# A change to a kernel

A Trainium2 kernel in raw Bass. Each change is traced through the code before it is run; then its result is given, and at the end why.

## The inputs

From the reference program:

~~~python
kernel_name = 'mk_seq_preln_d1_jaxref_r4_7b5705'
_drawn_inputs = setup_inputs
def setup_inputs(seed: int=0):
    np.random.seed(seed)
    _w = jnp.asarray
    def _L0_attn_setup():
        import jax, jax.numpy as jnp
        import numpy as np
        D_MODEL = 512
        N_HEADS = 32
        N_KV_HEADS = 8
        D_K = D_MODEL // N_HEADS
        REPS = N_HEADS // N_KV_HEADS
        B, S = (2, 512)
        key = jax.random.key(seed)
        ks = jax.random.split(key, 6)
        sd = 1.0 / np.sqrt(D_MODEL)
        return {'x': jax.random.normal(ks[0], (B, S, D_MODEL), jnp.float32), 'Wq': jax.random.normal(ks[1], (D_MODEL, N_HEADS * D_K), jnp.float32) * sd, 'bq': jnp.zeros((N_HEADS * D_K,), jnp.float32), 'Wk': jax.random.normal(ks[2], (D_MODEL, N_KV_HEADS * D_K), jnp.float32) * sd, 'bk': jnp.zeros((N_KV_HEADS * D_K,), jnp.float32), 'Wv': jax.random.normal(ks[3], (D_MODEL, N_KV_HEADS * D_K), jnp.float32) * sd, 'bv': jnp.zeros((N_KV_HEADS * D_K,), jnp.float32), 'Wo': jax.random.normal(ks[4], (N_HEADS * D_K, D_MODEL), jnp.float32) * sd, 'bo': jnp.zeros((D_MODEL,), jnp.float32)}
    _L0_attn_in = _L0_attn_setup()
    def _L0_ffn_setup():
        import jax, jax.numpy as jnp
        import numpy as np
        NUM_EXPERTS_PER_TOK = 2
        key = jax.random.key(seed)
        k1, k2, k3, k4 = jax.random.split(key, 4)
        B, S, D, O, E = (4, 512, 512, 512, 8)
        x = jax.random.normal(k1, (B, S, D), dtype=jnp.float32)
        gate_w = jax.random.normal(k2, (E, D), dtype=jnp.float32) * (1.0 / np.sqrt(D))
        expert_w = jax.random.normal(k3, (E, O, D), dtype=jnp.float32) * (1.0 / np.sqrt(D))
        expert_b = jax.random.normal(k4, (E, O), dtype=jnp.float32) * 0.01
        return {'x': x, 'gate_w': gate_w, 'expert_w': expert_w, 'expert_b': expert_b}
    _L0_ffn_in = _L0_ffn_setup()
    _d = {'L0_attn_x': _L0_attn_in['x'], 'L0_attn_Wq': _L0_attn_in['Wq'], 'L0_attn_bq': _L0_attn_in['bq'], 'L0_attn_Wk': _L0_attn_in['Wk'], 'L0_attn_bk': _L0_attn_in['bk'], 'L0_attn_Wv': _L0_attn_in['Wv'], 'L0_attn_bv': _L0_attn_in['bv'], 'L0_attn_Wo': _L0_attn_in['Wo'], 'L0_attn_bo': _L0_attn_in['bo'], 'L0_ffn_gate_w': _L0_ffn_in['gate_w'], 'L0_ffn_expert_w': _L0_ffn_in['expert_w'], 'L0_ffn_expert_b': _L0_ffn_in['expert_b']}
    _x0 = _d['L0_attn_x']
    _d['L0_attn_x'] = jax.random.normal(jax.random.fold_in(jax.random.key(seed), 1), (1, 2048, 512), dtype=_x0.dtype)
    del _x0
    return _d
def setup_inputs(seed=0):
    import zlib
    import numpy as np
    out = dict(_drawn_inputs(seed))
    spreads = {'L0_attn_bq': (0.0, 0.312),
     'L0_attn_bk': (0.0, 0.8),
     'L0_attn_bv': (0.0, 0.1),
     'L0_attn_bo': (0.0, 0.1)}
    factors = {'L0_ffn_expert_b': 8.0}
    for name, (base, spread) in spreads.items():
        noise = np.random.default_rng([zlib.crc32(name.encode()), seed]).standard_normal(out[name].shape)
        drawn = base * np.exp(spread * noise) if base else spread * noise
        out[name] = jnp.asarray(drawn.astype(out[name].dtype))
    for name, factor in factors.items():
        out[name] = (out[name] * factor).astype(out[name].dtype)
    return out
~~~

## The kernel

This version passes the check below. Parts that the changes do not touch are left out, as marked.

~~~python
from contextlib import ExitStack
import concourse.bass as bass
from concourse import mybir
ALU = mybir.AluOpType
ACT = mybir.ActivationFunctionType
AX = mybir.AxisListType
F32 = mybir.dt.float32
BF16 = mybir.dt.bfloat16
U32 = mybir.dt.uint32
F32R = mybir.dt.float32r
P = 128
EPS = 1e-5
def preln_attention_moe(nc, x, Wq, bq, Wk, bk, Wv, bv, Wo, bo, gate_w, expert_w, expert_b, out):
    _, T, D = x.shape
    E = gate_w.shape[1]
    KVD = Wk.shape[1]
    DK = 16
    G = KVD // DK
    REP = D // KVD
    KD = D // P
# ... lines 21 to 23 left out
    NKT = T // P
# ... lines 25 to 27 left out
    Q_PART = [0, 1, 2, 0, 1, 0]
    K_PART = [0, 0, 0, 1, 1, 2]
    NTERM = len(Q_PART)
    CROW = NTERM * DK
# ... lines 32 to 35 left out
    UNITS = NKT * REP
    SBANKS = [0, 1, 7]
    RING = [("score", u) for u in range(UNITS)]
    RING.insert(REP * 2 + 3, ("outputs", 0))
# ... lines 40 to 45 stand in the diff
    x_t = x.rearrange("a (n p) d -> p (a n) d", p=P)
    out_t = out.rearrange("a (n p) d -> p (a n) d", p=P)
    with ExitStack() as ctx:
        def sb(name, shape, dt=F32):
            return ctx.enter_context(nc.sbuf_tensor(name, shape, dt))
        def sem(name):
# ... lines 52 to 58 stand in the diff
        be_sb = sb("be_sb", [P, D])
        ident = sb("ident", [P, P])
# ... lines 61 to 66 stand in the diff
        rstd = sb("rstd", [P, TT])
        mv2 = sb("mv2", [P, NKT, 2])
        std2 = sb("std2", [P, NKT])
        rstd2 = sb("rstd2", [P, NKT])
# ... lines 71 to 74 left out
        negmax = sb("negmax", [REP * TT, P])
        shift = sb("shift", [REP * TT, 3, P], BF16)
# ... lines 77 to 91 stand in the diff
            made = []
            for turn in turns:
                with ExitStack() as stack:
                    made.append([stack.enter_context(nc.sbuf_tensor(name, shape, dt)) for name, shape, dt in turn])
            return made
# ... lines 97 to 105 stand in the diff
             ("arena_p", [P, 8192], F32),
# ... lines 107 to 119 stand in the diff
        xn = arena_p[:, 0:2048].rearrange("p (n d) -> p n d", d=D)
        xT = arena_p[:, 2048:4096].rearrange("p (k s) -> p k s", k=KD)
        wq_sb = arena_p[:, 4096:6144].rearrange("p (k n) -> p k n", k=KD)
        wk_sb = arena_p[:, 6144:6656].rearrange("p (k n) -> p k n", k=KD)
        wv_sb = arena_p[:, 6656:7168].rearrange("p (k n) -> p k n", k=KD)
# ... lines 125 to 131 left out
        x_ready = sem("x_ready")
        wa_dma = sem("wa_dma")
# ... lines 134 to 140 stand in the diff
        xn_ready = sem("xn_ready")
        t_full = sem("t_full")
# ... lines 143 to 177 left out
        we_split = sem("we_split")
        wlo_ready = sem("wlo_ready")
        elo_ready = sem("elo_ready")
        at_full = sem("at_full")
        at_hi = sem("at_hi")
        at_evac = sem("at_evac")
# ... lines 184 to 190 stand in the diff
        xt_full = sem("xt_full")
# ... lines 192 to 210 stand in the diff
        block = ctx.enter_context(nc.Block())
        @block.gpsimd
        def _(pool):
            pool.memset(ident[:, :], 0.0).then_inc(pool_step, 1)
# ... lines 215 to 232 stand in the diff
            pool.memset(k_st[CROW:SROW, 1:G, :], 1.0).then_inc(ones_ready, 1)
            pool.wait_ge(ones_ready, 2)
            pool.wait_ge(v_evac, 1 + NC)
            with pool.Fori(0, G) as g:
                pool.wait_ge(pv_done, PRING // REP + NKT * NC * g)
                pool.tensor_copy(v_cur[:, :, 0:DK], v_all[:, :, bass.ds(g * DK, DK)]).then_inc(v_ready, 1)
            pool.wait_ge(wc_dma, 16 * (4 + E))
            pool.wait_ge(s_full, UNITS * N)
            for c in range(NC):
                pool.dma_start(x2_all[:, c * TT:(c + 1) * TT, :], x_t[:, c * TT:(c + 1) * TT, :]).then_inc(xr_dma, 16)
                pool.wait_ge(xr_dma, 16 * (c + 1))
# ... lines 244 to 249 stand in the diff
                if c == 1:
                    sp.wait_ge(x_dma[0], 16)
                    sp.sem_inc(x_ready, 1)
                sp.dma_start(x_all[:, c * TT:(c + 1) * TT, :], x_t[:, c * TT:(c + 1) * TT, :]).then_inc(x_dma[c], 16)
            for c in range(1, NC):
                sp.wait_ge(x_dma[c], 16)
                sp.sem_inc(x_ready, 1)
            def wait_first(s, value):
                sp.wait_ge(s, value)
                sp.sem_inc(sp_passed, 1)
# ... lines 260 to 267 left out
            def load_keys(groups, done):
                for t in range(NTERM):
                    src = k_parts[K_PART[t]].rearrange("(g d) s -> d g s", d=DK)
                    sp.dma_start(k_st[t * DK:(t + 1) * DK, groups, :], src[:, groups, :]).then_inc(done, 16)
            def load_queries(j):
                g, qc, slot = j // NC, j % NC, j % SLOTS
                for t in range(NTERM):
                    src = q_parts[Q_PART[t]].rearrange("(f d) s -> d f s", d=DK)
# ... lines 276 to 311 left out
            def load_heads(c):
                src = heads_out[bass.ds(c, 1)].squeeze(0)
                sp.dma_start(at[:, bass.ds((c + 1) % 2, 1), :, :].squeeze(1),
                             src[:, :, 1:G + 1, :].rearrange("p t g f -> p t (g f)")).then_inc(at_dma, 16)
            sp.wait_ge(o_dma, 1 + 16 * (N - 2))
            sp.wait_ge(v_ready, G)
# ... lines 318 to 322 left out
            sp.wait_ge(o_dma, 1 + 16 * (N + 1))
            sp.wait_ge(at_dma, 16)
            load_heads(1)
            with sp.Fori(2, NC) as c:
# ... lines 327 to 334 stand in the diff
        def _(act):
            for s, n in ((t_evac, 2), (proj_evac, 5), (p_ready, 3)):
                act.sem_inc(s, n)
# ... lines 338 to 344 left out
            act.wait_ge(consts, 1)
# ... lines 346 to 377 left out
            with act.Fori(0, N) as i:
                for u in range(UNITS):
# ... lines 380 to 384 left out
                    act.activation(probs[:, u % PRING, :], bank[:, ring_bank(("score", u)), :],
                                   ACT.Exp, scale=SCALE).then_inc(p_ready, 1)
            copy_outputs(N)
            def hi(dst, src):
                return act.activation(dst, src, ACT.Copy)
            def expert_hi(e, dst):
                hi(dst, we_raw[:, bass.ds(e, 1), :, :].squeeze(1)).then_inc(we_split, 1)
            def attention_hi(c):
                for t in range(TT):
                    act.wait_ge(at_full, TT * c + t + 1)
                    hi(atT_hi[:, t % 2, :, :],
                       bank[:, 2 + t % 2, :].rearrange("p (k s) -> p k s", k=KD)).then_inc(at_hi, 1)
            act.wait_ge(pv_done, PRING // REP + NKT * N)
# ... lines 398 to 420 stand in the diff
            pe.wait_ge(consts, 4)
            def transpose_tile(n, src, ready, t):
                pe.wait_ge(ready, n[0])
                pe.wait_ge(t_evac, n[1])
                for k in range(KD):
                    mm = pe.transpose(bank[:, 6 + t % 2, k * P:(k + 1) * P], src[:, t, k * P:(k + 1) * P], ident[:, :])
                mm.then_inc(t_full, 1)
            with pe.Fori(0, NC) as c:
# ... lines 429 to 432 left out
                for u in range(5):
                    pe.wait_ge(proj_evac, 5 * c + u + 1)
                    for k in range(KD):
                        w = wk_sb[:, k, :] if u == 0 else wq_sb[:, k, (u - 1) * P:u * P]
                        mm = pe.matmul(bank[:, u, :], w, xT[:, k, :], start=(k == 0), stop=(k == KD - 1))
                    mm.then_inc(proj_full, 1)
                pe.wait_ge(v_evac, c + 1)
                for t in range(TT):
                    for k in range(KD):
                        mm = pe.matmul(bank[:, 5, t * KVD:(t + 1) * KVD], xT[:, k, t * P:(t + 1) * P],
                                       wv_sb[:, k, :], start=(k == 0), stop=(k == KD - 1))
                mm.then_inc(v_full, 1)
            def max_unit(j, m):
# ... lines 446 to 448 left out
                for q in range(2):
                    mm = pe.matmul(bank[:, 2 + 2 * (m % 2) + q, :], q_flat[0:CROW, bass.ds(qo, P)],
# ... lines 451 to 473 left out
            def value_product(i, kt):
                pe.wait_ge(p_ready, len(SBANKS) + UNITS * i + REP * (kt + 1))
                for h in range(REP):
                    mm = pe.matmul(bank[32 * h:32 * h + 32, 6, :], v_cur[:, kt, :],
# ... lines 478 to 480 left out
            def output_transpose(i):
# ... lines 482 to 486 left out
                for t in range(TT):
                    mm = pe.transpose(bank[:, B_OUT, t * P:(t + 1) * P], o_acc[:, t * P:(t + 1) * P], ident[:, :])
# ... lines 489 to 540 left out
            def product(out_, lhs, rhs, first=True, last=True):
                terms = [(lhs[0], rhs[0]), (lhs[1], rhs[0]), (lhs[0], rhs[1])]
                for q, (a, w) in enumerate(terms):
                    for k in range(KD):
                        mm = pe.matmul(out_, a(k), w(k), start=(q == 0 and k == 0), stop=(q == 2 and k == KD - 1))
                return mm
# ... lines 547 to 550 left out
            def transpose_attention(n, t, half):
                pe.wait_ge(at_evac, n + 1)
                for k in range(KD):
                    mm = pe.transpose(bank[:, 2 + t % 2, k * P:(k + 1) * P], at[:, half, t, k * P:(k + 1) * P], ident[:, :])
                mm.then_inc(at_full, 1)
            def attention_chunk(c, half, last):
                for t in range(TT):
                    if t < TT - 1:
                        transpose_attention(c * TT + t + 1, t + 1, half)
                    elif not last:
                        pe.wait_ge(at_dma, 16 * (c + 2))
                        transpose_attention(c * TT + TT, 0, 1 - half)
                    pe.wait_ge(at_evac, 2 + TT * c + t + 1)
                    pe.wait_ge(x2_ready, TT * c + t + 1)
                    product(bank[:, 4 + t % 2, :],
                            [lambda k: atT_hi[:, t % 2, k, :], lambda k: atT_lo[:, t % 2, k, :]],
                            [lambda k: wo_hi[:, k, :], lambda k: wo_lo[:, k, :]]).then_inc(wo_full, 1)
            pe.wait_ge(at_dma, 16)
# ... lines 569 to 629 stand in the diff
                    n[0] += 1
                    ins.then_inc(s, 1)
                    dve.wait_ge(s, base + n[0])
                    dve.sem_inc(dve_passed, 1)
                return link
            STEPS_N, STEPS_S = TT * 2 + 1, 5 * 2
            def normalise_chunk(c):
                link = chain(step_n, STEPS_N * c)
                dve.wait_ge(x_ready, c + 1)
                for t in range(TT):
                    link(dve.bn_stats(stats[:, t, :], x_all[:, bass.ds(c * TT + t, 1), :].squeeze(1)))
                for t in range(TT):
                    link(dve.bn_aggr(mv[:, t, :], stats[:, t, :]))
# ... lines 643 to 650 left out
            def split_chunk(c):
                link = chain(step_s, STEPS_S * c)
                for u in range(5):
                    dve.wait_ge(hi_ready, 5 * c + u + 1)
                    link(dve.tensor_tensor(qf[:, u, :], qf[:, u, :], parts[:, u, 0, :], ALU.subtract))
                    link(dve.tensor_copy(parts[:, u, 1, :], qf[:, u, :]))
                    dve.tensor_tensor(parts[:, u, 2, :], qf[:, u, :], parts[:, u, 1, :],
                                      ALU.subtract).then_inc(parts_ready, 1)
                dve.wait_ge(v_full, c + 1)
                dve.tensor_tensor(v_all[:, bass.ds(c * TT, TT), :], bank[:, 5, :].rearrange("p (t n) -> p t n", t=TT),
                                  bv_sb[:, :, :], ALU.add).then_inc(v_evac, 1)
            normalise_chunk(0)
            with dve.Fori(0, NC - 1) as c:
                normalise_chunk(c + 1)
                split_chunk(c)
            split_chunk(NC - 1)
# ... lines 667 to 673 stand in the diff
                               AX.X).then_inc(m_done, 1)
            def combine_max(j):
                dve.wait_ge(m_done, 2 + MUNITS * (j + 1))
                dve.reduce_max(max_q[:, :], max_kc[:, :].rearrange("p (r c) -> p r c", c=2),
                               AX.X).then_inc(maxq_ready, 1)
            def make_shift(j, part):
                base = 3 * j
                if part == 0:
                    dve.wait_ge(mT_full, j + 1)
                    dve.wait_ge(shift_dma, 1 + 48 * j)
                    dve.tensor_scalar(negmax[:, :], bank[0:REP * TT, B_MAX, 0:P], -1.0, None,
                                      ALU.mult).then_inc(neg_ready, 1)
# ... lines 686 to 732 left out
            def expert_lo(e, e_hi):
                dve.wait_ge(we_split, e + 1)
                dve.tensor_tensor(we_lo[:, bass.ds(e, 1), :, :].squeeze(1), we_raw[:, bass.ds(e, 1), :, :].squeeze(1), e_hi,
                                  ALU.subtract).then_inc(elo_ready, 1)
            def attention_lo(n, t):
                dve.wait_ge(at_hi, n + 1)
                dve.tensor_tensor(atT_lo[:, t % 2, :, :], bank[:, 2 + t % 2, :].rearrange("p (k s) -> p k s", k=KD),
                                  atT_hi[:, t % 2, :, :], ALU.subtract).then_inc(at_evac, 1)
            STEPS_C = TT * 2 + 1
            def attention_chunk(c, last):
                base = STEPS_C * c
                def passed(step):
                    dve.wait_ge(step_c, base + step)
                    dve.sem_inc(dve_passed, 1)
                for t in range(TT):
                    if not (last and t == TT - 1):
                        attention_lo(c * TT + t + 1, t + 1)
                    tile = x2_all[:, bass.ds(c * TT + t, 1), :].squeeze(1)
                    dve.wait_ge(wo_full, TT * c + t + 1)
# ... lines 752 to 758 stand in the diff
                    dve.wait_ge(x2_ready, 2 + TT * c + t + 1)
                    dve.sem_inc(dve_passed, 1)
# ... lines 761 to 764 left out
                dve.tensor_copy(mv2[:, bass.ds(c * TT, TT), :], mv[:, :, :]).then_inc(step_c, 1)
                passed(2 * TT + 1)
                dve.sem_inc(mv2_ready, 1)
            attention_lo(0, 0)
            with dve.Fori(0, NC - 1) as c:
# ... lines 770 to 772 left out
            dve.reciprocal(rstd2[:, :], std2[:, :]).then_inc(step_c, 1)
            dve.wait_ge(step_c, STEPS_C * NC + 1)
            def normalise_tile(n, b):
# ... lines 776 to 836 stand in the diff
    import numpy as np
    import concourse.bacc as bacc
# ... lines 839 to 841 left out
    for name in _INS:
# ... lines 843 to 845 left out
        if name == "L0_ffn_gate_w":
            a = a.T
        if name in ("L0_attn_bq", "L0_attn_bk"):
            a = a.reshape(-1, P).T
# ... lines 850 to 856 left out
~~~

## The check

Each version is built for the chip and then run in the instruction-level simulator with its race detector on. The run must end, and the outputs must be finite and agree with the reference within bounds. A version can fail by a data race, a semaphore race, a deadlock, NaN or inf, wrong values, a read of memory that it has not written, or a refusal by the build. The simulator fills memory that was never written with NaN and refuses most reads of bytes that still belong to an earlier tile. The race detector takes semaphore waits and drains, with what follows from them, as order. Queue order serves between TensorE's matmuls and transposes, except in the row-tile case below; on another engine it does not order a compute instruction's write after an earlier compute instruction's read, whatever the distance. It also counts as data races, when nothing orders them, two engines on one PSUM bank and 32-partition quadrant, reads included; two matmuls from different row tiles of one tiling mode into one bank and quadrant; and two Pool instructions in which different Q7 cores both read or both write the same 16 partitions, the cores being counted from each operand's start partition. A wait on an engine's compute instruction covers its earlier compute instructions. Most reads of SBUF or PSUM bytes last written under another tensor's name are refused, padding included.

## Change 1, to the kernel above

~~~diff
--- before.py
+++ after.py
@@ -40,6 +40,10 @@
     RING.insert(REP * 5 + 4, ("maxima", 0))
     assert len(RING) % len(SBANKS) == 0
     MUNITS = REP * TT * NKC // 2
+    NS = 2 * T // P + E - 1
+    SR = 4
+    slots_x = nc.dram_tensor("slots_x", [NS * P, D], F32).ap()
+    slots_y = nc.dram_tensor("slots_y", [NS * P, D], F32).ap()
     q_parts = nc.dram_tensor("q_parts", [3, D, T], BF16).ap()
     k_parts = nc.dram_tensor("k_parts", [3, KVD, T], BF16).ap()
     heads_out = nc.dram_tensor("heads_out", [NC, P, TT, G + 1, REP * DK], F32).ap()
@@ -52,7 +56,6 @@
             return ctx.enter_context(nc.semaphore(name))
         bank = ctx.enter_context(nc.psum_tensor("bank", [P, 8, CH], F32))
         v_cur = sb("v_cur", [P, NKT, 2 * DK])
-        wo_hi = sb("wo_hi", [P, KD, D], F32R)
         wg_sb = sb("wg_sb", [P, KD, E])
         wg_hi = sb("wg_hi", [P, KD, E], F32R)
         wg_lo = sb("wg_lo", [P, KD, E], F32R)
@@ -61,6 +64,13 @@
         bq_sb = sb("bq_sb", [P, KD])
         bk_sb = sb("bk_sb", [P, 1])
         bo_sb = sb("bo_sb", [P, D])
+        ones = sb("ones", [P, P])
+        before = sb("before", [P, P])
+        before_tile = sb("before_tile", [P, NKT + 1, E])
+        upto = sb("upto", [P, E, E])
+        rev = sb("rev", [P, NKT, E])
+        steps128 = sb("steps128", [P, E, NKT])
+        slot_no = sb("slot_no", [1, NS, E])
         stats = sb("stats", [P, TT, 6])
         mv = sb("mv", [P, TT, 2])
         std = sb("std", [P, TT])
@@ -77,15 +87,10 @@
         o_acc = sb("o_acc", [P, CH])
         o_rec = sb("o_rec", [P, TT, REP, 1])
         o_norm = sb("o_norm", [P, TT, REP, DK])
-        iota_f = sb("iota_f", [P, E])
-        xn2 = sb("xn2", [P, 2, D])
-        logits = sb("logits", [P, 2, E])
-        top = sb("top", [P, 2, 8])
-        top_i = sb("top_i", [P, 2, 8], U32)
-        top_f = sb("top_f", [P, 2, 2])
-        g_exp = sb("g_exp", [P, 2, 3])
-        g_w = sb("g_w", [P, 2, 2])
-        g_tmp = sb("g_tmp", [P, 2, E])
+        gates = sb("gates", [P, NKT, E])
+        g_w = sb("g_w", [P, 2, NKT, 1])
+        slot_i = sb("slot_i", [P, 2, NKT], U32)
+        expert_i = sb("expert_i", [1, NS], U32)
         g_pad = sb("g_pad", [P, 2, P])
         g_padT = sb("g_padT", [P, 2, P])
         def in_turn(*turns):
@@ -97,9 +102,29 @@
         with nc.sbuf_tensor("we_raw", [P, E, KD, D], F32) as we_raw:
             pass
         we_lo = sb("we_lo", [P, E, KD, D], F32R)
-        with nc.sbuf_tensor("wo_raw", [P, KD, D], F32) as wo_raw:
-            pass
-        wo_lo = sb("wo_lo", [P, KD, D], F32R)
+        ((wo_raw, wo_hi), (wo_lo,), (xn2, logits, logits2, pick, first, second, chosen, top, g_exp, totals, counts,
+                                     tiles_of, grid, grid8, slot_f, expert_cmp, expert_f)) = in_turn(
+            [("wo_raw", [P, KD, D], F32), ("wo_hi", [P, KD, D], F32R)],
+            [("wo_lo", [P, KD, D], F32R)],
+            [("xn2", [P, SR, D], F32),
+             ("logits", [P, NKT, E], F32),
+             ("logits2", [P, NKT, E], F32),
+             ("pick", [P, NKT, E], F32),
+             ("first", [P, NKT, E], F32),
+             ("second", [P, NKT, E], F32),
+             ("chosen", [P, NKT + 1, E], F32),
+             ("top", [P, 4, NKT, 1], F32),
+             ("g_exp", [P, 3, NKT, 1], F32),
+             ("totals", [P, P], F32),
+             ("counts", [P, E], F32),
+             ("tiles_of", [P, 3, E], F32),
+             ("grid", [P, E, NKT], F32),
+             ("grid8", [P, E, E], F32),
+             ("slot_f", [P, 2, NKT], F32),
+             ("expert_cmp", [1, NS, E], F32),
+             ("expert_f", [1, NS], F32)])
+        xs = sb("xs", [P, SR, D])
+        ys = sb("ys", [P, SR, D])
         (arena_q, arena_k, arena_p, v_all), = in_turn(
             [("arena_q", [P, 8192], F32),
              ("arena_k", [P, 8192], F32),
@@ -107,13 +132,10 @@
              ("v_all", [P, NKT, KVD], F32)])
         x2_all = sb("x2_all", [P, NKT, D])
         EA = 6
-        we_hi_a = sb("we_hi_a", [P, EA, KD, D], F32R)
-        (atT_hi, atT_lo, at), (we_hi_b, x2T_hi, x2T_lo) = in_turn(
-            [("atT_hi", [P, 2, KD, P], F32R), ("atT_lo", [P, 2, KD, P], F32R),
+        (_, atT_hi, atT_lo, at), (we_hi, x2T_hi, x2T_lo) = in_turn(
+            [("we_hi_early", [P, EA, KD, D], F32R), ("atT_hi", [P, 2, KD, P], F32R), ("atT_lo", [P, 2, KD, P], F32R),
              ("at", [P, 2, TT, D], F32)],
-            [("we_hi_b", [P, E - EA, KD, D], F32R), ("x2T_hi", [P, 2, KD, P], F32R), ("x2T_lo", [P, 2, KD, P], F32R)])
-        def we_hi(e):
-            return we_hi_a[:, e, :, :] if e < EA else we_hi_b[:, e - EA, :, :]
+            [("we_hi", [P, E, KD, D], F32R), ("x2T_hi", [P, 2, KD, P], F32R), ("x2T_lo", [P, 2, KD, P], F32R)])
         x_all = arena_q[:, 0:8192].rearrange("p (n d) -> p n d", d=D)
         qf = arena_k[:, 1792:4352].rearrange("p (u s) -> p u s", u=5)
         parts = arena_k[:, 4352:8192].bitcast(BF16).rearrange("p (u a s) -> p u a s", u=5, a=3)
@@ -134,7 +156,7 @@
         wc_dma = sem("wc_dma")
         consts = sem("consts")
         ident_ready = sem("ident_ready")
-        iota_ready = sem("iota_ready")
+        eye_ready = sem("eye_ready")
         pool_step = sem("pool_step")
         mv_ready = sem("mv_ready")
         std_ready = sem("std_ready")
@@ -184,7 +206,6 @@
         wo_full = sem("wo_full")
         x2_ready = sem("x2_ready")
         step_c = sem("step_c")
-        step_g = sem("step_g")
         mv2_ready = sem("mv2_ready")
         std2_ready = sem("std2_ready")
         xn2_ready = sem("xn2_ready")
@@ -192,19 +213,32 @@
         xt_hi = sem("xt_hi")
         xt_evac = sem("xt_evac")
         gl_full = sem("gl_full")
-        gl_evac = sem("gl_evac")
+        step_g = sem("step_g")
         gd_ready = sem("gd_ready")
         ge_ready = sem("ge_ready")
+        chosen_ready = sem("chosen_ready")
+        tot_full = sem("tot_full")
+        tot_ready = sem("tot_ready")
+        rank_full = sem("rank_full")
+        slots_ready = sem("slots_ready")
+        expert_ready = sem("expert_ready")
+        zero_dma = sem("zero_dma")
+        sc_dma = [sem(f"sc_dma{b}") for b in range(SR)]
         gw_ready = sem("gw_ready")
         gT_full = sem("gT_full")
         gT_evac = sem("gT_evac")
+        bias_full = sem("bias_full")
+        bias_done = sem("bias_done")
+        xs_dma = [sem(f"xs_dma{b}") for b in range(SR)]
         y_full = sem("y_full")
-        y_done = sem("y_done")
+        y_evac = sem("y_evac")
+        ys_dma = [sem(f"ys_dma{b}") for b in range(SR)]
+        yt_dma = [sem(f"yt_dma{b}") for b in range(SR)]
+        sum1 = sem("sum1")
+        sum2 = sem("sum2")
         out_dma = sem("out_dma")
         sp_passed = sem("sp_passed")
         dve_passed = sem("dve_passed")
-        YU = E + 1
-        YR = 3
         def ring_bank(entry):
             return SBANKS[RING.index(entry) % len(SBANKS)]
         B_OUT, B_MAX = ring_bank(("outputs", 0)), ring_bank(("maxima", 0))
@@ -215,18 +249,36 @@
             pool.wait_ge(pool_step, 1)
             pool.affine_select(out=ident[:, :], in_=ident[:, :], compare_op=ALU.not_equal, fill=1.0,
                                base=0, pattern=[[-1, P]], channel_multiplier=1).then_inc(ident_ready, 1)
-            pool.iota(iota_f[:, :], [[1, E]], base=0, channel_multiplier=0,
-                      allow_small_or_imprecise_dtypes=True).then_inc(iota_ready, 1)
+            pool.memset(ones[:, :], 1.0).then_inc(pool_step, 1)
+            pool.memset(before[:, :], 1.0).then_inc(pool_step, 1)
+            pool.memset(upto[:, :, :], 1.0).then_inc(pool_step, 1)
+            pool.wait_ge(pool_step, 4)
+            pool.affine_select(out=before[:, :], in_=before[:, :], compare_op=ALU.is_gt, fill=0.0,
+                               base=0, pattern=[[1, P]], channel_multiplier=-1).then_inc(pool_step, 1)
+            pool.affine_select(out=upto[:, :, :], in_=upto[:, :, :], compare_op=ALU.is_ge, fill=0.0,
+                               base=0, pattern=[[1, E], [-1, E]], channel_multiplier=0).then_inc(pool_step, 1)
+            pool.iota(rev[:, :, :], [[0, NKT], [-1, E]], base=E, channel_multiplier=0,
+                      allow_small_or_imprecise_dtypes=True).then_inc(pool_step, 1)
+            pool.iota(steps128[:, :, :], [[0, E], [P, NKT]], base=0, channel_multiplier=0,
+                      allow_small_or_imprecise_dtypes=True).then_inc(pool_step, 1)
+            pool.iota(slot_no[:, :, :], [[1, NS], [0, E]], base=0, channel_multiplier=0,
+                      allow_small_or_imprecise_dtypes=True).then_inc(pool_step, 1)
+            pool.wait_ge(eye_ready, 1)
+            pool.affine_select(out=before_tile[:, :, :], in_=before_tile[:, :, :], compare_op=ALU.is_gt, fill=0.0,
+                               base=0, pattern=[[E, NKT + 1], [0, E]], channel_multiplier=-1).then_inc(pool_step, 1)
             pool.dma_start(wo_raw[:, :, :], Wo.rearrange("(k p) n -> p k n", p=P)).then_inc(wc_dma, 16)
             pool.dma_start(wg_sb[:, :, :], gate_w.rearrange("(k p) n -> p k n", p=P)).then_inc(wc_dma, 16)
+            pool.wait_ge(pool_step, 10)
             pool.wait_ge(consts, 4)
+            for z in range(NS):
+                pool.dma_start(slots_x[z * P:(z + 1) * P, :], be_sb[:, :]).then_inc(zero_dma, 16)
+            pool.wait_ge(zero_dma, 16 * NS)
             pool.dma_start(be_sb[0:E, :], expert_b).then_inc(wc_dma, 16)
             pool.dma_start(bo_sb[:, :], bo.partition_broadcast(P)).then_inc(wc_dma, 16)
             for e in range(E):
                 pool.dma_start(we_raw[:, e, :, :],
                                expert_w[e].rearrange("(k p) n -> p k n", p=P)).then_inc(wc_dma, 16)
             pool.wait_ge(ident_ready, 1)
-            pool.wait_ge(iota_ready, 1)
             pool.memset(k_st[CROW:SROW, 0, :], 1.0).then_inc(ones_ready, 1)
             pool.wait_ge(parts_stored, 1 + 16 * 5 * NC)
             pool.wait_ge(ones_ready, 1)
@@ -244,6 +296,21 @@
                 for t in range(TT):
                     tile = x2_all[:, c * TT + t, :]
                     pool.tensor_tensor(tile, tile, bo_sb[:, :], ALU.add).then_inc(xb_ready, 1)
+            pool.wait_ge(slots_ready, 1)
+            for n in range(NKT):
+                pool.wait_ge(xn2_ready, NKT + n + 1)
+                for a in range(2):
+                    pool.indirect_dma_start(slots_x, bass.IndirectOffsetOnAxis(ap=slot_i[:, a, n:n + 1], axis=0),
+                                            xn2[:, n % SR, :], None).then_inc(sc_dma[n % SR], 16)
+            for b in range(SR):
+                pool.wait_ge(ys_dma[b], 16 * (len(range(b, NS, SR)) + 1))
+            pool.wait_ge(xt_evac, 2 + NKT + NS)
+            for n in range(NKT):
+                pool.wait_ge(sum2, n + 1)
+                for a, buf in enumerate((xs, ys)):
+                    pool.indirect_dma_start(buf[:, n % SR, :], None, slots_y,
+                                            bass.IndirectOffsetOnAxis(ap=slot_i[:, a, n:n + 1],
+                                                                      axis=0)).then_inc(yt_dma[n % SR], 16)
         @block.sync
         def _(sp):
             for c in range(NC):
@@ -327,8 +394,27 @@
                 wait_first(at_full, TT * (c - 1))
                 wait_first(at_dma, 16 * c)
                 load_heads(c)
+            def load_slots(s, b):
+                sp.dma_start(xs[:, b, :], slots_x[bass.ds(s * P, P), :]).then_inc(xs_dma[b], 16)
+            def store_slots(s, b):
+                wait_first(y_evac, SR + s + 1)
+                sp.dma_start(slots_y[bass.ds(s * P, P), :], ys[:, b, :]).then_inc(ys_dma[b], 16)
+            for b in range(SR):
+                sp.wait_ge(sc_dma[b], 32 * (NKT // SR))
+            for b in range(SR):
+                load_slots(b, b)
+            with sp.Fori(0, (NS - SR) // SR) as m:
+                for b in range(SR):
+                    wait_first(xt_full, NKT + m * SR + b + 1)
+                    load_slots((m + 1) * SR + b, b)
+                    store_slots(m * SR + b, b)
+            for s in range((NS - SR) // SR * SR, NS):
+                if s + SR < NS:
+                    sp.wait_ge(xt_full, NKT + s + 1)
+                    load_slots(s + SR, s % SR)
+                store_slots(s, s % SR)
             with sp.Fori(0, NKT) as n:
-                wait_first(y_done, YR + YU * (n + 1))
+                wait_first(sum2, SR + n + 1)
                 sp.dma_start(out_t[:, bass.ds(n, 1), :], x2_all[:, bass.ds(n, 1), :]).then_inc(out_dma, 16)
             sp.wait_ge(out_dma, 16 * NKT)
         @block.scalar
@@ -398,23 +484,39 @@
             with act.Fori(0, NC - 1) as c:
                 attention_hi(c)
                 for q in range(2):
-                    expert_hi(2 * c + q, we_hi_a[:, bass.ds(2 * c + q, 1), :, :].squeeze(1))
+                    expert_hi(2 * c + q, we_hi[:, bass.ds(2 * c + q, 1), :, :].squeeze(1))
             attention_hi(NC - 1)
             act.wait_ge(mv2_ready, NC)
             act.activation(std2[:, :], mv2[:, :, 1], ACT.Sqrt, bias=eps_sb[:, 0:1]).then_inc(std2_ready, 1)
             act.wait_ge(wo_full, NKT)
             for e in range(EA, E):
-                hi(we_hi(e), we_raw[:, e, :, :]).then_inc(we_split, 1)
-            def gate_tile(n, b):
-                act.wait_ge(xt_full, n + 1)
-                hi(x2T_hi[:, b, :, :], bank[:, 6, :].rearrange("p (k s) -> p k s", k=KD)).then_inc(xt_hi, 1)
-                act.wait_ge(gd_ready, n + 1)
-                act.activation(g_exp[:, b, 1:2], g_exp[:, b, 0:1], ACT.Exp).then_inc(ge_ready, 1)
-                act.wait_ge(gT_full, n + 1)
-                act.activation(g_padT[:, b, :], bank[:, 7, P:2 * P], ACT.Copy).then_inc(gT_evac, 1)
+                hi(we_hi[:, e, :, :], we_raw[:, e, :, :]).then_inc(we_split, 1)
+            def transposed_hi(q, b):
+                act.wait_ge(xt_full, q + 1)
+                hi(x2T_hi[:, b, :, :], bank[:, 5 + b, :].rearrange("p (k s) -> p k s", k=KD)).then_inc(xt_hi, 1)
+            def output_evac(s, b):
+                act.wait_ge(y_full, s + 1)
+                act.wait_ge(ys_dma[b], 16 * (s // SR + 1) if isinstance(s, int) else 16 * (s // SR) + 16)
+                act.activation(ys[:, b, :], bank[:, b, :], ACT.Copy).then_inc(y_evac, 1)
             with act.Fori(0, NKT // 2) as m:
                 for b in range(2):
-                    gate_tile(2 * m + b, b)
+                    transposed_hi(2 * m + b, b)
+            act.wait_ge(gd_ready, 1)
+            act.activation(g_exp[:, 1, :, :], g_exp[:, 0, :, :], ACT.Exp).then_inc(ge_ready, 1)
+            with act.Fori(0, NKT // 2) as m:
+                for b in range(2):
+                    act.wait_ge(gT_full, 2 * m + b + 1)
+                    act.activation(g_padT[:, b, :], bank[:, 7, b * P:(b + 1) * P], ACT.Copy).then_inc(gT_evac, 1)
+            def slot_step(s, b):
+                if not (isinstance(s, int) and s == NS - 1):
+                    transposed_hi(NKT + s + 1, (b + 1) % 2)
+                output_evac(s, b)
+            transposed_hi(NKT, 0)
+            with act.Fori(0, NS // SR) as m:
+                for b in range(SR):
+                    slot_step(m * SR + b, b)
+            for s in range(NS // SR * SR, NS):
+                slot_step(s, s % SR)
         @block.tensor
         def _(pe):
             pe.wait_ge(ident_ready, 1)
@@ -569,61 +671,77 @@
             transpose_attention(0, 0, 1)
             for c in range(NC):
                 attention_chunk(c, (c + 1) % 2, c == NC - 1)
-            def transpose_x(n, b):
-                pe.wait_ge(xn2_ready, n + 1)
+            def transpose_x(q, b, src):
+                pe.wait_ge(xt_evac, q + 1)
                 for k in range(KD):
-                    mm = pe.transpose(bank[:, 6, k * P:(k + 1) * P], xn2[:, b, k * P:(k + 1) * P], ident[:, :])
+                    mm = pe.transpose(bank[:, 5 + b, k * P:(k + 1) * P], src[:, k * P:(k + 1) * P], ident[:, :])
                 mm.then_inc(xt_full, 1)
             def halves(b):
                 return [lambda k: x2T_hi[:, b, k, :], lambda k: x2T_lo[:, b, k, :]]
-            def gate_logits(n, b):
-                pe.wait_ge(xt_evac, n + 1)
-                product(bank[:, 7, 0:E], halves(b),
-                        [lambda k: wg_hi[:, k, :], lambda k: wg_lo[:, k, :]]).then_inc(gl_full, 1)
-            def transpose_gate(n, b):
-                pe.wait_ge(gw_ready, n + 1)
-                pe.transpose(bank[:, 7, P:2 * P], g_pad[:, b, :], ident[:, :]).then_inc(gT_full, 1)
-            def expert(n, b, e):
-                pe.wait_ge(y_done, YU * n + e + 1)
-                product(bank[:, e % YR, :], halves(b),
-                        [lambda k: we_hi(e)[:, k, :], lambda k: we_lo[:, e, k, :]]).then_inc(y_full, 1)
-            def expert_tile(n, b, first, last):
-                nb = 1 - b
-                for e in range(E):
-                    if e == 1 and first:
-                        transpose_gate(0, 0)
-                    if e == (2 if first else 0) and not last:
-                        transpose_x(n + 1, nb)
-                    if e == 4 and not last:
-                        gate_logits(n + 1, nb)
-                    if e == 6 and not last:
-                        transpose_gate(n + 1, nb)
-                    if first:
-                        pe.wait_ge(elo_ready, e + 1)
-                    expert(n, b, e)
-                pe.wait_ge(gT_evac, n + 1)
-                pe.wait_ge(y_done, YU * n + E + 1)
-                pe.matmul(bank[:, E % YR, :], g_padT[:, b, :], be_sb[:, :], start=True, stop=True).then_inc(y_full, 1)
             pe.wait_ge(onorm_ready, N + 2)
-            transpose_x(0, 0)
-            gate_logits(0, 0)
-            expert_tile(0, 0, True, False)
-            expert_tile(1, 1, False, False)
-            with pe.Fori(1, NKT // 2 - 1) as m:
+            pe.wait_ge(x2_ready, 2 + NKT)
+            pe.wait_ge(xn2_ready, 1)
+            transpose_x(0, 0, xn2[:, 0, :])
+            for n in range(NKT):
+                if n < NKT - 1:
+                    pe.wait_ge(xn2_ready, n + 2)
+                    transpose_x(n + 1, (n + 1) % 2, xn2[:, (n + 1) % SR, :])
+                pe.wait_ge(xt_evac, 2 + n + 1)
+                mm = product(bank[:, 7, n * E:(n + 1) * E], halves(n % 2),
+                             [lambda k: wg_hi[:, k, :], lambda k: wg_lo[:, k, :]])
+            mm.then_inc(gl_full, 1)
+            pe.wait_ge(chosen_ready, 1)
+            pe.matmul(bank[:, 4, 256:256 + P], chosen[:, 0:NKT, :].rearrange("p n e -> p (n e)"), ones[:, :],
+                      start=True, stop=True).then_inc(tot_full, 1)
+            pe.wait_ge(tot_ready, 1)
+            pe.matmul(bank[:, 4, 0:P + E], before[:, :], chosen[:, :, :].rearrange("p n e -> p (n e)"),
+                      start=True, stop=False)
+            pe.matmul(bank[:, 4, 0:P + E], totals[:, :], before_tile[:, :, :].rearrange("p n e -> p (n e)"),
+                      start=False, stop=True).then_inc(rank_full, 1)
+            with pe.Fori(0, NKT // 2) as m:
                 for b in range(2):
-                    expert_tile(2 * m + b, b, False, False)
-            expert_tile(NKT - 2, 0, False, False)
-            expert_tile(NKT - 1, 1, False, True)
+                    n = 2 * m + b
+                    pe.wait_ge(gw_ready, n + 1)
+                    pe.transpose(bank[:, 7, b * P:(b + 1) * P], g_pad[:, b, :], ident[:, :]).then_inc(gT_full, 1)
+                    pe.wait_ge(gT_evac, n + 1)
+                    pe.wait_ge(bias_done, n + 1)
+                    pe.matmul(bank[:, b, :], g_padT[:, b, :], be_sb[:, :], start=True, stop=True).then_inc(bias_full, 1)
+            def transpose_slots(s, b):
+                pe.wait_ge(xs_dma[b], 16 * (s // SR + 1) if isinstance(s, int) else 16 * (s // SR) + 16)
+                transpose_x(NKT + s, b % 2, xs[:, b, :])
+            def slot_step(s, b):
+                expert = pe.value_load(expert_i[0:1, bass.ds(s, 1)], min_val=0, max_val=E - 1)
+                if not (isinstance(s, int) and s == NS - 1):
+                    transpose_slots(s + 1, (b + 1) % SR)
+                pe.wait_ge(xt_evac, 2 + NKT + s + 1)
+                pe.wait_ge(y_evac, s + 1)
+                product(bank[:, b, :], halves(b % 2),
+                        [lambda k: we_hi[:, bass.ds(expert, 1), k, :].squeeze(1),
+                         lambda k: we_lo[:, bass.ds(expert, 1), k, :].squeeze(1)]).then_inc(y_full, 1)
+            pe.wait_ge(elo_ready, E)
+            pe.wait_ge(expert_ready, 1)
+            pe.wait_ge(bias_done, 2 + NKT)
+            transpose_slots(0, 0)
+            with pe.Fori(0, NS // SR) as m:
+                for b in range(SR):
+                    slot_step(m * SR + b, b)
+            for s in range(NS // SR * SR, NS):
+                slot_step(s, s % SR)
         @block.vector
         def _(dve):
             for s, n in ((v_evac, 1), (parts_stored, 1), (pv_done, PRING // REP), (m_done, 2), (neg_ready, 1),
                          (shift_dma, 1), (onorm_ready, 1), (o_dma, 1), (x2_ready, 2),
-                         (at_evac, 2), (y_done, YR)):
+                         (at_evac, 2), (xt_evac, 2), (bias_done, 2), (y_evac, SR), (sum2, SR),
+                         *((ys_dma[b], 16) for b in range(SR))):
                 dve.sem_inc(s, n)
             dve.memset(eps_sb[:, :], EPS).then_inc(consts, 1)
             dve.memset(v_cur[:, :, DK:2 * DK], 1.0).then_inc(consts, 1)
             dve.memset(g_pad[:, :, :], 0.0).then_inc(consts, 1)
             dve.memset(be_sb[:, :], 0.0).then_inc(consts, 1)
+            dve.wait_ge(ident_ready, 1)
+            dve.reduce_sum(gates[:, 0, :], ident[:, :].rearrange("p (n e) -> p e n", e=E), AX.X).then_inc(consts, 1)
+            dve.wait_ge(consts, 5)
+            dve.tensor_copy(before_tile[:, :, :], gates[:, 0:1, :].to_broadcast([P, NKT + 1, E])).then_inc(eye_ready, 1)
             def chain(s, base):
                 n = [0]
                 def link(ins):
@@ -667,7 +785,6 @@
             dve.wait_ge(wo_split, 2)
             dve.tensor_tensor(wo_lo[:, :, :], wo_raw[:, :, :], wo_hi[:, :, :], ALU.subtract).then_inc(wlo_ready, 1)
             dve.tensor_tensor(wg_lo[:, :, :], wg_sb[:, :, :], wg_hi[:, :, :], ALU.subtract).then_inc(wlo_ready, 1)
-            dve.wait_ge(iota_ready, 1)
             def reduce_unit(j, m):
                 dve.wait_ge(m_full, MUNITS * j + m + 1)
                 dve.reduce_max(max_kc[:, m:m + 1], bank[:, 2 + 2 * (m % 2):4 + 2 * (m % 2), :].rearrange("p a s -> p (a s)"),
@@ -752,7 +869,7 @@
                     dve.wait_ge(xb_ready, TT * c + t + 1)
                     dve.tensor_tensor(tile, bank[:, 4 + t % 2, :], tile, ALU.add).then_inc(x2_ready, 1)
                     if t == 0:
-                        expert_lo(c, we_hi_a[:, bass.ds(c, 1), :, :].squeeze(1))
+                        expert_lo(c, we_hi[:, bass.ds(c, 1), :, :].squeeze(1))
                     else:
                         passed(2 * t - 1)
                         dve.bn_aggr(mv[:, t - 1, :], stats[:, t - 1, :]).then_inc(step_c, 1)
@@ -776,61 +893,98 @@
                 dve.tensor_scalar(xn2[:, b, :], x2_all[:, bass.ds(n, 1), :].squeeze(1),
                                   mv2[:, bass.ds(n, 1), 0], rstd2[:, bass.ds(n, 1)],
                                   ALU.subtract, ALU.mult).then_inc(xn2_ready, 1)
-                dve.wait_ge(xt_hi, n + 1)
-                dve.tensor_tensor(x2T_lo[:, b, :, :], bank[:, 6, :].rearrange("p (k s) -> p k s", k=KD),
+            def transposed_lo(q, b):
+                dve.wait_ge(xt_hi, q + 1)
+                dve.tensor_tensor(x2T_lo[:, b, :, :], bank[:, 5 + b, :].rearrange("p (k s) -> p k s", k=KD),
                                   x2T_hi[:, b, :, :], ALU.subtract).then_inc(xt_evac, 1)
-            STEPS_G = 8
-            def gate_top2(n, b):
-                link = chain(step_g, STEPS_G * n)
-                dve.wait_ge(gl_full, n + 1)
-                link(dve.tensor_copy(logits[:, b, :], bank[:, 7, 0:E]))
-                link(dve.max(top[:, b, :], logits[:, b, :]))
-                link(dve.max_index(top_i[:, b, :], top[:, b, :], logits[:, b, :]))
-                dve.tensor_tensor(g_exp[:, b, 0:1], top[:, b, 1:2], top[:, b, 0:1], ALU.subtract).then_inc(gd_ready, 1)
-                link(dve.tensor_copy(top_f[:, b, :], top_i[:, b, 0:2]))
-                return link
-            def gate_weights(n, b, link):
-                dve.wait_ge(ge_ready, n + 1)
-                link(dve.tensor_scalar(g_exp[:, b, 2:3], g_exp[:, b, 1:2], 1.0, None, ALU.add))
-                link(dve.reciprocal(g_w[:, b, 0:1], g_exp[:, b, 2:3]))
-                link(dve.tensor_tensor(g_w[:, b, 1:2], g_exp[:, b, 1:2], g_w[:, b, 0:1], ALU.mult))
-                dve.tensor_scalar(g_tmp[:, b, :], iota_f[:, :], top_f[:, b, 1:2], g_w[:, b, 1:2],
-                                  ALU.is_equal, ALU.mult)
-                link(dve.tensor_scalar(g_pad[:, b, 0:E], iota_f[:, :], top_f[:, b, 0:1], g_w[:, b, 0:1],
-                                       ALU.is_equal, ALU.mult))
-                dve.tensor_tensor(g_pad[:, b, 0:E], g_pad[:, b, 0:E], g_tmp[:, b, :], ALU.add).then_inc(gw_ready, 1)
-            def add_expert(n, b, e):
+            for n in range(2):
+                normalise_tile(n, n)
+            with dve.Fori(0, NKT // SR) as m:
+                for b in range(SR):
+                    transposed_lo(SR * m + b, b % 2)
+                    if b < 2:
+                        normalise_tile(SR * m + b + 2, b + 2)
+                    else:
+                        normalise_tile((SR * m + b + 2) % NKT, b - 2)
+            link = chain(step_g, 0)
+            tok = [P, NKT, E]
+            dve.wait_ge(gl_full, 1)
+            link(dve.memset(chosen[:, NKT:NKT + 1, :], 0.0))
+            link(dve.tensor_copy(logits[:, :, :], bank[:, 7, 0:NKT * E].rearrange("p (n e) -> p n e", e=E)))
+            def choose(src, a, mask):
+                link(dve.reduce_max(top[:, 2 * a, :, :].squeeze(2), src[:, :, :], AX.X))
+                link(dve.tensor_tensor(pick[:, :, :], src[:, :, :], top[:, 2 * a, :, :].to_broadcast(tok), ALU.is_equal))
+                link(dve.tensor_tensor(pick[:, :, :], pick[:, :, :], rev[:, :, :], ALU.mult))
+                link(dve.reduce_max(top[:, 2 * a + 1, :, :].squeeze(2), pick[:, :, :], AX.X))
+                link(dve.tensor_tensor(mask[:, :, :], rev[:, :, :], top[:, 2 * a + 1, :, :].to_broadcast(tok),
+                                       ALU.is_equal))
+            choose(logits, 0, first)
+            link(dve.scalar_tensor_tensor(logits2[:, :, :], first[:, :, :], -3e38, logits[:, :, :], ALU.mult, ALU.add))
+            choose(logits2, 1, second)
+            dve.tensor_tensor(chosen[:, 0:NKT, :], first[:, :, :], second[:, :, :], ALU.add).then_inc(chosen_ready, 1)
+            dve.tensor_tensor(g_exp[:, 0, :, :], top[:, 2, :, :], top[:, 0, :, :], ALU.subtract).then_inc(gd_ready, 1)
+            dve.wait_ge(tot_full, 1)
+            dve.tensor_copy(totals[:, :], bank[:, 4, 256:256 + P]).then_inc(tot_ready, 1)
+            dve.wait_ge(ge_ready, 1)
+            link(dve.tensor_scalar(g_exp[:, 2, :, :], g_exp[:, 1, :, :], 1.0, None, ALU.add))
+            link(dve.reciprocal(g_w[:, 0, :, :], g_exp[:, 2, :, :]))
+            link(dve.tensor_tensor(g_w[:, 1, :, :], g_exp[:, 1, :, :], g_w[:, 0, :, :], ALU.mult))
+            dve.wait_ge(rank_full, 1)
+            link(dve.tensor_copy(counts[:, :], bank[:, 4, P:P + E]))
+            link(dve.tensor_tensor(grid[:, :, :], counts[:, :].unsqueeze(2).to_broadcast([P, E, NKT]), steps128[:, :, :],
+                                   ALU.is_gt))
+            link(dve.reduce_sum(tiles_of[:, 0, :], grid[:, :, :], AX.X))
+            link(dve.tensor_tensor(grid8[:, :, :], tiles_of[:, 0:1, :].to_broadcast([P, E, E]), upto[:, :, :], ALU.mult))
+            link(dve.reduce_sum(tiles_of[:, 1, :], grid8[:, :, :], AX.X))
+            link(dve.tensor_tensor(tiles_of[:, 2, :], tiles_of[:, 1, :], tiles_of[:, 0, :], ALU.subtract))
+            link(dve.tensor_scalar(tiles_of[:, 2, :], tiles_of[:, 2, :], float(P), None, ALU.mult))
+            link(dve.tensor_tensor(pick[:, :, :], bank[:, 4, 0:P].rearrange("p (n e) -> p n e", e=E),
+                                   tiles_of[:, 2:3, :].to_broadcast(tok), ALU.add))
+            link(dve.tensor_tensor(logits[:, :, :], pick[:, :, :], first[:, :, :], ALU.mult))
+            link(dve.tensor_tensor(logits2[:, :, :], pick[:, :, :], second[:, :, :], ALU.mult))
+            link(dve.reduce_sum(slot_f[:, 0, :], logits[:, :, :], AX.X))
+            link(dve.reduce_sum(slot_f[:, 1, :], logits2[:, :, :], AX.X))
+            dve.tensor_copy(slot_i[:, :, :], slot_f[:, :, :]).then_inc(slots_ready, 1)
+            link(dve.tensor_tensor(expert_cmp[:, :, :], tiles_of[0:1, 1:2, :].to_broadcast([1, NS, E]),
+                                   slot_no[:, :, :], ALU.is_le))
+            link(dve.reduce_sum(expert_f[:, :], expert_cmp[:, :, :], AX.X))
+            link(dve.tensor_scalar(expert_f[:, :], expert_f[:, :], float(E - 1), None, ALU.min))
+            dve.tensor_copy(expert_i[:, :], expert_f[:, :]).then_inc(expert_ready, 1)
+            link(dve.tensor_tensor(first[:, :, :], first[:, :, :], g_w[:, 0, :, :].to_broadcast(tok), ALU.mult))
+            link(dve.tensor_tensor(second[:, :, :], second[:, :, :], g_w[:, 1, :, :].to_broadcast(tok), ALU.mult))
+            link(dve.tensor_tensor(gates[:, :, :], first[:, :, :], second[:, :, :], ALU.add))
+            def gate_columns(n, b):
+                dve.tensor_copy(g_pad[:, b, 0:E], gates[:, bass.ds(n, 1), :].squeeze(1)).then_inc(gw_ready, 1)
+            def add_bias(n, b):
                 tile = x2_all[:, bass.ds(n, 1), :].squeeze(1)
-                dve.wait_ge(y_full, YU * n + e + 1)
-                dve.wait_ge(y_done, YR + YU * n + e)
-                dve.scalar_tensor_tensor(tile, bank[:, e % YR, :], g_pad[:, b, e:e + 1], tile,
-                                         ALU.mult, ALU.add).then_inc(y_done, 1)
-            def expert_tile(n, b, first, last):
-                nb = 1 - b
-                dve.wait_ge(gw_ready, n + 1)
-                if not last:
-                    normalise_tile(n + 1, nb)
-                for e in range(E):
-                    if first and e < E - 4:
-                        expert_lo(e + 4, we_hi(e + 4))
-                    add_expert(n, b, e)
-                    if e == 3 and not last:
-                        link = gate_top2(n + 1, nb)
-                    if e == 4 and not last:
-                        gate_weights(n + 1, nb, link)
-                tile = x2_all[:, bass.ds(n, 1), :].squeeze(1)
-                dve.wait_ge(y_full, YU * n + E + 1)
-                dve.wait_ge(y_done, YR + YU * n + E)
-                dve.tensor_tensor(tile, bank[:, E % YR, :], tile, ALU.add).then_inc(y_done, 1)
-            normalise_tile(0, 0)
-            gate_weights(0, 0, gate_top2(0, 0))
-            expert_tile(0, 0, True, False)
-            expert_tile(1, 1, False, False)
-            with dve.Fori(1, NKT // 2 - 1) as m:
+                dve.wait_ge(bias_full, n + 1)
+                dve.tensor_tensor(tile, bank[:, b, :], tile, ALU.add).then_inc(bias_done, 1)
+            gate_columns(0, 0)
+            gate_columns(1, 1)
+            for n in range(NKT):
+                if n + 2 < NKT:
+                    if n + 2 >= SR:
+                        dve.wait_ge(sc_dma[(n + 2) % SR], 32 * ((n + 2) // SR))
+                        dve.sem_inc(dve_passed, 1)
+                    normalise_tile(n + 2, (n + 2) % SR)
+                add_bias(n, n % 2)
+                if n + 2 < NKT:
+                    gate_columns(n + 2, n % 2)
+                if n % 4 == 3:
+                    e = E // 2 + n // 4
+                    expert_lo(e, we_hi[:, e, :, :])
+            with dve.Fori(0, (NS - 1) // 2) as m:
                 for b in range(2):
-                    expert_tile(2 * m + b, b, False, False)
-            expert_tile(NKT - 2, 0, False, False)
-            expert_tile(NKT - 1, 1, False, True)
+                    transposed_lo(NKT + 2 * m + b, b)
+            transposed_lo(NKT + NS - 1, 0)
+            for n in range(NKT):
+                dve.wait_ge(yt_dma[n % SR], 32 * (n // SR + 1))
+                dve.wait_ge(bias_done, 2 + n + 1)
+                dve.scalar_tensor_tensor(x2_all[:, n, :], xs[:, n % SR, :], g_w[:, 0, n, :], x2_all[:, n, :],
+                                         ALU.mult, ALU.add).then_inc(sum1, 1)
+                dve.wait_ge(sum1, n + 1)
+                dve.scalar_tensor_tensor(x2_all[:, n, :], ys[:, n % SR, :], g_w[:, 1, n, :], x2_all[:, n, :],
+                                         ALU.mult, ALU.add).then_inc(sum2, 1)
 _INS = ["L0_attn_x", "L0_attn_Wq", "L0_attn_bq", "L0_attn_Wk", "L0_attn_bk", "L0_attn_Wv", "L0_attn_bv",
         "L0_attn_Wo", "L0_attn_bo", "L0_ffn_gate_w", "L0_ffn_expert_w", "L0_ffn_expert_b"]
 def kernel(**inputs):
~~~

### Trace

1. Hunks in order.
 - Constants NS = 32+8-1 = 39 and SR = 4; DRAM `slots_x`, `slots_y` of 4992 x 512.
 - `wo_hi` moves into an `in_turn`; new constants `ones`, `before`, `before_tile`, `upto`, `rev`, `steps128`, `slot_no`.
 - Old per-tile gate buffers go; `gates`, `g_w`, `slot_i`, `expert_i` come.
 - `in_turn` of `wo_raw`/`wo_hi`, `wo_lo`, and `xn2` with the gate scratch; then `xs`, `ys`; one `we_hi`.
 - Semaphores: `y_done` and `iota_ready` go; `sc_dma`, `xs_dma`, `ys_dma`, `yt_dma`, `sum1`, `sum2` and others come.
 - Pool: constants, zero fill, scatters, gathers. SP: slot loads and stores. ACT: transposes, exp, gate copies, slot evacuation. PE: logits, counts, bias, slots with a loaded expert number. DVE: presets, routing, bias, final sums.

2. Space. `in_turn` closes every stack, so `xs` and `ys` start where `wo_raw` started.
 - `xs` (8192 B) covers `wo_raw`/`wo_lo`/`xn2`; `ys` (8192 B) covers `wo_hi` and the scratch.
 - Scratch: 5x512 + 544 + 256 + 192 + 512 + 32 + 96 + 512 + 256 + 128 + 1248 + 156 = 6492 B, inside 8192.
 - Arena 3x32768 + 8192 = 106496, against `x2_all` 32768 + 73728 (65536+8192; the early turn is 49152+8192+16384 = 73728), the same 106496.
 - Fixed: 106496 + `we_lo` 65536 + 16384 = 188416. Printed small tensors: `v_cur` 2048, wg 384, `be_sb` 2048, `ident` 512, biases 2068, new constants 4096, norm statistics about 416, `negmax` and `shift` 1280, `o_*` 3136, `gates` to `expert_i` 924, pads 2048, in all 18960. Total 207376 against about 208 KiB.
 - The old layout gives 206796 by the same sum, so growth is about 580 B. The undisclosed declarations (max buffers a few hundred) leave around 5 KB. It appears to fit, though padding is not printed.

3. Does the overlay lose live bytes?
 - `xn2` over `wo_lo`: DVE's last attention tile passed `wo_full` at 16, after PE's last read.
 - `xs` over `xn2`: SP waits `sc_dma[b]` at 32*4 = 128 for all b before `load_slots`. Each residue has four tiles and two scatters each, 128. Closed.
 - `ys` over the scratch: the first `ys` write follows `y_full` 1, which follows PE's `bias_done` 18, which follows every DVE scratch instruction. ACT's own `g_exp` read went through `ge_ready` into that chain.

4. `we_hi` experts 6 and 7 land on `atT_*` and `at[0]`; `x2T_*` land on `at[1]`. ACT writes them after `wo_full` at NKT, and `x2T_lo` follows `xt_hi`. Experts 0 to 5 are written and read under the name `we_hi`. `expert_lo` runs for 0..3 in the chunks and 4..7 at n = 3, 7, 11, 15, giving `elo_ready` 8.

5. Pool constants. `pool_step`: 1 for ident, 3 memsets (4), 2 selects (6), 3 iotas (9), one select (10). Waits of 4 and 10 match.
 - DVE's `reduce_sum` over ident gives 1 where p%8 == e; the copy waits `consts` 5; Pool waits `eye_ready`. The select keeps 8n > p, that is p//8 < n. Only `ident_ready` precedes it on DVE, so there is no cycle.
 - `be_sb` is zero at `consts` 4; 39 fills, wait 624, then the bias DMA overwrites it. Ordered.

6. First pass of `xn2`. Two tiles before the loop, then at q = 4m+b tile q+2 into slot (b+2)%4. q=0: tile 2, slot 2. q=7 (m=1, b=3): tile 9, slot 1, held tile 5, transposed. q=14, 15: tiles 0 and 1 again, slots 0 and 1. `xn2_ready` reaches 18.
 - Later tiles 2..15 bring 32; scatter n waits 16+n+1, so n=0 meets 17, the second tile 0. Slot 0 is rewritten at tile 4 after `sc_dma[0]` 32, and tile 12 after 96. Closed.

7. PSUM in gating. Transposes use banks 5 and 6; q waits `xt_evac` q+1 with preset 2, so q=2 needs tile 0 evacuated. `x2T_*[b]` is rewritten only after `xt_full` for q+2, which PE issues after product q.
 - Sixteen products share bank 7, each with its own start. The Trainium skill's PSUM page says such a start clears bits and not data, and no two groups are open together, so earlier columns survive.
 - Bank 4 is free at `x2_ready` 18; the totals are copied before `tot_ready` releases the rank group.

8. Routing arithmetic. `rev` is 8..1, so the maximum picks the lowest index. `before` keeps m > p, a strict prefix; `totals` times `before_tile` adds earlier tiles; column 16 gives counts, with `chosen[16]` zeroed. Tiles are ceil(count/128), the inclusive prefix minus its own times 128 is the base. At most 39 tiles, so indices stay below 4992. The count of inclusive <= s is the expert, clamped to 7. Consecutive dependent DVE instructions pass `link` or another completed chain.

9. Does `add_bias(n)` write `x2_all[n]` while `normalise_tile(n)` still reads it? For n=5 the normalise is issued at iteration 3, before `gate_columns(5)`. `add_bias(5)` waits `bias_full` 6, behind `gw_ready` 6, whose increment covers the earlier DVE read. Closed. For n=0, 1 the linked routing covers it. `g_pad[b]` is rewritten after `bias_full` of the same b, behind the transpose.

10. Slots. PE, ACT and SP: s=0 waits preset `y_evac` 1 and `ys_dma[0]` 16. s=4 needs `y_evac` 5 (slot 0 evacuated) and `ys_dma[0]` 32 (slot 0 stored). SP loads s+4 after `xt_full` 16+s+1: loop m = 0..7 loads 4..35 and stores 0..31, the tail loads 36..38 and stores 32..38. PE: 9x4 then 36, 37, 38; DVE: 19x2 plus s=38 on b=0, matching 38%2. PE at s needs load s+1, issued at SP step s-3, which waits only on older work. No cycle, and no two DMAs in flight on one `xs_dma` or `ys_dma` semaphore.

11. The dynamic operand: `expert_i` is U32 on partition 0, read after `expert_ready`, and indexes a free dimension only. Legal by the partition rule.

12. Finish. Pool waits `ys_dma` 16*11, 16*11, 16*11, 16*10 and `xt_evac` 57 = 2+16+39, so `xs`, `ys` and all of `slots_y` are settled. Gather n=4 waits `sum2` 5, tile 0 done. DVE waits 32 per round on `yt_dma`, then `sum1`, then `sum2`; SP stores at SR+n+1.

13. Do scatters race with each other? Their slot rows are disjoint by construction and the zero fill is waited. A detector that took the whole of `slots_x` for each scatter would object, but nothing printed shows that.

14. Weighing: no fault was found. The riskiest new access is `xs` loaded over `xn2`, closed by `sp.wait_ge(sc_dma[b], 32 * (NKT // SR))`. Residual doubt lies in the space margin, the scatters and register expressions. The forecast is a pass.

Verdict before the run: it passes the check (chance of passing: 77 in 100).

### Result

The version passed the check.

## Why change 1 passed

A near version read memory that it had not written, or went out of bounds:

~~~text
RuntimeError: Attempt to read data for sbuf tensor we_hi (id: 77) accessed memory that's potentially conflicting with
  - early (line 100, 
~~~

From that version to this one (the hunks that bear on the fault; 7 others are left out):

~~~diff
--- before.py
+++ after.py
@@ -133,6 +133,6 @@
         x2_all = sb("x2_all", [P, NKT, D])
         EA = 6
-        (early, atT_hi, atT_lo, at), (we_hi, x2T_hi, x2T_lo) = in_turn(
-            [("early", [P, EA, KD, D], F32R), ("atT_hi", [P, 2, KD, P], F32R), ("atT_lo", [P, 2, KD, P], F32R),
+        (_, atT_hi, atT_lo, at), (we_hi, x2T_hi, x2T_lo) = in_turn(
+            [("we_hi_early", [P, EA, KD, D], F32R), ("atT_hi", [P, 2, KD, P], F32R), ("atT_lo", [P, 2, KD, P], F32R),
              ("at", [P, 2, TT, D], F32)],
             [("we_hi", [P, E, KD, D], F32R), ("x2T_hi", [P, 2, KD, P], F32R), ("x2T_lo", [P, 2, KD, P], F32R)])
@@ -485,5 +485,5 @@
                 attention_hi(c)
                 for q in range(2):
-                    expert_hi(2 * c + q, early[:, bass.ds(2 * c + q, 1), :, :].squeeze(1))
+                    expert_hi(2 * c + q, we_hi[:, bass.ds(2 * c + q, 1), :, :].squeeze(1))
             attention_hi(NC - 1)
             act.wait_ge(mv2_ready, NC)
@@ -870,5 +870,5 @@
                     dve.tensor_tensor(tile, bank[:, 4 + t % 2, :], tile, ALU.add).then_inc(x2_ready, 1)
                     if t == 0:
-                        expert_lo(c, early[:, bass.ds(c, 1), :, :].squeeze(1))
+                        expert_lo(c, we_hi[:, bass.ds(c, 1), :, :].squeeze(1))
                     else:
                         passed(2 * t - 1)
~~~

The easiest place to break was the weight buffer that lives across two `in_turn` turns. Experts 0 to 5 are converted while `atT_hi`, `atT_lo` and `at` are still in use, yet PE later reads all eight through one tensor with a loaded index, `we_hi[:, bass.ds(expert, 1), k, :]`.

The passing version writes the early six under that same name: `expert_hi(2 * c + q, we_hi[:, bass.ds(2 * c + q, 1), :, :].squeeze(1))`. The first turn's leading entry is bound to `_` and only reserves 49152 bytes. So the early writes miss `atT_*` and `at`, and experts 6 and 7 land there only after `act.wait_ge(wo_full, NKT)`.

The near version wrote those bytes through `early` and read experts 0 to 3 through it in `expert_lo(c, early[...])`. Later reads used `we_hi`. The message names both: a read of `we_hi` conflicting with `early`. The first such read is likely DVE's `expert_lo` for expert 4, since the message names no instruction.

The deciding rule is the check's: most reads of SBUF or PSUM bytes last written under another tensor's name are refused. Both layouts put the same bytes at the same offsets, so the near fault looks like the checker's alone; not run on a chip. The 7 other hunks of that diff are not printed; they are given as not bearing on the fault.

The trace in hindsight. The forecast was right. Step 4 decided it: "Experts 0 to 5 are written and read under the name `we_hi`", with the 49152-byte offset placing experts 6 and 7 on `atT_*` and `at[0]`. It did not state the naming rule beside it.

One false phrase. Step 5: "Only `ident_ready` precedes it on DVE". `dve.wait_ge(consts, 5)` also precedes the copy, met by DVE's own five increments, so there is still no cycle.

Recounted and right: 6492 scratch bytes, 207376 total, `pool_step` 10, `xn2_ready` 18 then 32, `sc_dma` 128, 39 slots, 16 x 11, 11, 11, 10 and 57.

Step 2's margin rested on undisclosed declarations; step 13 left open how scatters into `slots_x` are judged. The pass settles both for build and simulator, not for a chip.

To carry over. When a buffer overlaid through `in_turn` is filled early and read late, check that every write and every read of its bytes goes through the same tensor name, and that the placeholder in the earlier turn keeps live neighbours off those bytes.
